# Conditioned hyperbolic transformer block: attention, MLP and Möbius residual additions

A Trainium2 kernel in Tile, and a series of changes to it. Each change is traced through the code, then its result is given.

At B = 128 and FF = 1,024 the kernel has 64 token tiles, handled as eight groups (`NSG` = 8) of G = 8 tiles, each group as four attention pairs, and `NJ` is 8. Python generators decide the code order: `attention_all` advances one active pair by one segment per step, while `follow()` advances the Möbius addition and MLP of the oldest finished group in `behind`. TensorE works in a PSUM pool of four one-bank slots plus one four-bank tile for the scores; VectorE and ScalarE drain the results, GpSimd helps to scale them once they are in SBUF, and DMA queues move the inputs and outputs. Semaphores for the data dependencies are generated, except between two TensorE instructions on one tile, which get queue order only, and a tile's slot is released only after all its accessors. A wait for a slot is harmless where the accessors that free it stand earlier in the code, and can close a circle where they stand later.

## The inputs

The reference program's inputs, by name, type and shape:

~~~text
x: float32 [128, 64, 256]
cond_1024: float32 [128, 256]
L0_cond_w_q: float32 [256, 256]
L0_cond_b_q: float32 [256]
L0_cond_w_k: float32 [256, 256]
L0_cond_b_k: float32 [256]
L0_cond_w_v: float32 [256, 256]
L0_cond_b_v: float32 [256]
L0_cond_w_o: float32 [256, 256]
L0_cond_b_o: float32 [256]
L0_cond_w_f1: float32 [256, 1024]
L0_cond_b_f1: float32 [1024]
L0_cond_w_f2: float32 [1024, 256]
L0_cond_b_f2: float32 [256]
L0_cond_w_ada: float32 [256, 1536]
L0_cond_b_ada: float32 [1536]
~~~

## The kernel

This version passes the check below.

~~~python
import math
from contextlib import ExitStack
import concourse.bass as bass
import concourse.tile as tile
from concourse import mybir
from concourse.masks import make_identity
from concourse._compat import with_exitstack
F32 = mybir.dt.float32
I32 = mybir.dt.int32
AF = mybir.ActivationFunctionType
ALU = mybir.AluOpType
AX = mybir.AxisListType
MAXT = 0.9999899864196777
A = math.atanh(MAXT)
EPS = 1e-7
EPS2 = EPS * EPS
LN_EPS = 1e-6
def _beta(a, b):
    return math.exp(math.lgamma(a) + math.lgamma(b) - math.lgamma(a + b))
@with_exitstack
def kernel_body(
    ctx: ExitStack,
    tc: tile.TileContext,
    x: bass.AP,
    cond: bass.AP,
    w_q: bass.AP,
    b_q: bass.AP,
    w_k: bass.AP,
    b_k: bass.AP,
    w_v: bass.AP,
    b_v: bass.AP,
    w_o: bass.AP,
    b_o: bass.AP,
    w_f1: bass.AP,
    b_f1: bass.AP,
    w_f2: bass.AP,
    b_f2: bass.AP,
    w_ada: bass.AP,
    b_ada: bass.AP,
    out: bass.AP,
):
    nc = tc.nc
    P = 128
    B, S, D = x.shape
    H = 16
    HD = D // H
    FF = w_f1.shape[1]
    NJ = FF // P
    NT = B * S // P
    G = min(8, NT)
    NSG = NT // G
    R = _beta(HD / 2, 0.5) / _beta(D / 2, 0.5)
    assert S == 64 and D == 256 and G % 4 == 0 and NT % G == 0
    assert math.sqrt(H) / R < 1.0
    const = ctx.enter_context(tc.tile_pool(name="const", bufs=1))
    xp = ctx.enter_context(tc.tile_pool(name="xp", bufs=4))
    big = ctx.enter_context(tc.tile_pool(name="big", bufs=2))
    wk = ctx.enter_context(tc.tile_pool(name="wk", bufs=2))
    sm = ctx.enter_context(tc.tile_pool(name="sm", bufs=2))
    ps = ctx.enter_context(tc.tile_pool(name="ps", bufs=4, space=bass.MemoryType.PSUM))
    ps_sc = ctx.enter_context(tc.tile_pool(name="ps_sc", bufs=1, space=bass.MemoryType.PSUM))
    def bank(name):
        return ps.tile([P, 512], F32, tag="bank", name=name)
    ident = const.tile([P, P], F32, tag="ident", name="ident")
    make_identity(nc, ident)
    ones = const.tile([P, 1], F32, tag="ones", name="ones")
    nc.vector.memset(ones, 1.0)
    par = const.tile([P, 2], F32, tag="par", name="par")
    nc.vector.tensor_reduce(
        par, ident.rearrange("p (g e s) -> p e g s", e=2, s=HD), AX.XY, ALU.add
    )
    x_t = x.rearrange("(i a) s d -> (a s) i d", a=2)
    out_t = out.rearrange("(i a) s d -> (a s) i d", a=2)
    def load_x(sg):
        t = xp.tile([P, G, D], F32, tag="x", name=f"x{sg}")
        for h in range(2):
            n = G // 2
            nc.sync.dma_start(
                out=t[:, h * n : (h + 1) * n, :],
                in_=x_t[:, sg * G + h * n : sg * G + (h + 1) * n, :],
            )
        return t
    x_first = load_x(0)
    adaT = const.tile([P, 8, B], F32, tag="adaT", name="adaT")
    gate = const.tile([B, 2, D], F32, tag="gate", name="gate")
    cond_sb = wk.tile([B, D], F32, tag="junk_a", name="cond_sb")
    nc.sync.dma_start(out=cond_sb, in_=cond)
    wada = []
    for c in range(2):
        t = wk.tile([P, 6 * D], F32, tag="u", name=f"wada{c}")
        nc.scalar.dma_start(out=t, in_=w_ada[c * P : (c + 1) * P, :])
        wada.append(t)
    badaT = sm.tile([P, 12], F32, tag="badaT", name="badaT", bufs=1)
    nc.sync.dma_start(out=badaT, in_=b_ada.rearrange("(m p) -> p m", p=P))
    bgate = wk.tile([B, 2, D], F32, tag="w", name="bgate")
    for k, c in enumerate((2, 5)):
        nc.sync.dma_start(
            out=bgate[:, k, :], in_=b_ada[c * D : (c + 1) * D].partition_broadcast(B)
        )
    condT = sm.tile([P, 2, B], F32, tag="condT", name="condT", bufs=1)
    cps = bank("cps")
    for c in range(2):
        nc.tensor.transpose(
            cps[:, c * B : (c + 1) * B], cond_sb[:, c * P : (c + 1) * P], ident[:B, :B]
        )
    nc.vector.tensor_copy(condT.rearrange("p c b -> p (c b)"), cps[:, : 2 * B])
    for m in range(8):
        col = m if m < 4 else m + 2
        aps = bank(f"aps{m}")
        for c in range(2):
            nc.tensor.matmul(
                aps[:, :B],
                lhsT=wada[c][:, col * P : (col + 1) * P],
                rhs=condT[:, c, :],
                start=(c == 0),
                stop=(c == 1),
            )
        one = 1.0 if m % 4 >= 2 else 0.0
        nc.vector.tensor_scalar(
            adaT[:, m, :], aps[:, :B], badaT[:, col : col + 1], one, ALU.add, ALU.add
        )
    gps = bank("gps")
    for k, col in enumerate((2, 5)):
        for c in range(2):
            nc.tensor.matmul(
                gps[:B, k * D : (k + 1) * D],
                lhsT=condT[:, c, :],
                rhs=wada[c][:, col * D : (col + 1) * D],
                start=(c == 0),
                stop=(c == 1),
            )
    nc.vector.tensor_tensor(
        gate.rearrange("b k d -> b (k d)"),
        gps[:B, :],
        bgate.rearrange("b k d -> b (k d)"),
        ALU.add,
    )
    wqkv = const.tile([P, 2, 3 * D], F32, tag="wqkv", name="wqkv")
    bqkv = const.tile([P, 3 * D], F32, tag="bqkv", name="bqkv")
    for k, (w, b) in enumerate(((w_q, b_q), (w_k, b_k), (w_v, b_v))):
        nc.scalar.dma_start(
            out=wqkv[:, :, k * D : (k + 1) * D], in_=w.rearrange("(c p) f -> p c f", p=P)
        )
        nc.sync.dma_start(out=bqkv[:, k * D : (k + 1) * D], in_=b.partition_broadcast(P))
    wo = const.tile([P, 2, D], F32, tag="wo", name="wo")
    nc.scalar.dma_start(out=wo, in_=w_o.rearrange("(c p) f -> p c f", p=P))
    bo = const.tile([P, D], F32, tag="bo", name="bo")
    nc.sync.dma_start(out=bo, in_=b_o.partition_broadcast(P))
    w1 = const.tile([P, 2, FF], F32, tag="w1", name="w1")
    nc.scalar.dma_start(out=w1, in_=w_f1.rearrange("(c p) f -> p c f", p=P))
    b1 = const.tile([P, NJ], F32, tag="b1", name="b1")
    nc.sync.dma_start(out=b1, in_=b_f1.rearrange("(j p) -> p j", p=P))
    w2 = const.tile([P, NJ, D], F32, tag="w2", name="w2")
    nc.scalar.dma_start(out=w2, in_=w_f2.rearrange("(j p) f -> p j f", p=P))
    b2 = const.tile([P, D], F32, tag="b2", name="b2")
    nc.sync.dma_start(out=b2, in_=b_f2.partition_broadcast(P))
    def small(tag, shape=None, bufs=None, dtype=F32):
        return sm.tile(shape or [P, G], dtype, tag=tag, name=tag, bufs=bufs)
    def rsqrt(o, ss, tag):
        shape = list(ss.shape)
        ih = small(tag + "i", shape, bufs=1, dtype=I32)
        nc.vector.tensor_scalar(ih, ss.bitcast(I32), 1, None, ALU.logical_shift_right)
        nc.vector.tensor_scalar(o.bitcast(I32), ih, -1.0, float(0x5F3759DF), ALU.mult, ALU.add)
        hx = small(tag + "h", shape, bufs=1)
        nc.vector.tensor_scalar(hx, ss, -0.5, None, ALU.mult)
        t = small(tag + "t", shape, bufs=1)
        for _ in range(3):
            nc.vector.tensor_tensor(t, o, o, ALU.mult)
            nc.vector.tensor_tensor(t, t, hx, ALU.mult)
            nc.vector.scalar_tensor_tensor(o, t, 1.5, o, ALU.add, ALU.mult)
    def clip_factor(o, ss, tag):
        t = small(tag, list(o.shape))
        nc.vector.tensor_scalar(t, ss, EPS2, None, ALU.max)
        r = small(tag + "r", list(o.shape))
        rsqrt(r, t, tag)
        nc.vector.tensor_scalar(o, r, A, 1.0, ALU.mult, ALU.min)
    def atanh16(n, tag):
        for k in range(4):
            yield
            a = small(tag + "at_a", bufs=1)
            nc.vector.tensor_scalar(a, n, -1.0, 1.0, ALU.mult, ALU.add)
            nc.vector.scalar_tensor_tensor(a, n, 1.0, a, ALU.add, ALU.mult)
            c = small(tag + "at_c", bufs=1)
            rsqrt(c, a, tag + "at_r")
            yield
            nc.vector.tensor_tensor(c, c, a, ALU.mult)
            nc.vector.tensor_scalar(c, c, 1.0, None, ALU.add)
            d = small(tag + "at_d", bufs=1)
            nc.vector.reciprocal(d, c)
            m = small(f"{tag}at_n{k}", bufs=1)
            nc.vector.tensor_tensor(m, n, d, ALU.mult)
            n = m
        yield
        n2 = small(tag + "at_n2", bufs=1)
        nc.vector.tensor_tensor(n2, n, n, ALU.mult)
        t = small(tag + "at_t", bufs=1)
        nc.vector.tensor_scalar(t, n2, 1.0 / 15, None, ALU.mult)
        for k in range(6, 0, -1):
            nc.vector.scalar_tensor_tensor(t, t, 1.0 / (2 * k + 1), n2, ALU.add, ALU.mult)
        o = small(tag + "at_o", bufs=1)
        nc.vector.scalar_tensor_tensor(o, t, 1.0, n, ALU.add, ALU.mult)
        return o
    def norm_scalars(src, tag):
        mv = small(tag + "mv", [P, G, 2], bufs=1)
        for i in range(G):
            st = small(tag + "st", [P, 6], bufs=4)
            nc.vector.bn_stats(st, src[:, i, :])
            nc.vector.bn_aggr(mv[:, i, :], st)
            if i % 2:
                yield
        mean, var = mv[:, :, 0], mv[:, :, 1]
        vv = small(tag + "vv", bufs=3)
        nc.vector.tensor_tensor(vv, mean, mean, ALU.mult)
        nc.vector.tensor_tensor(vv, vv, var, ALU.add)
        nc.vector.tensor_scalar(vv, vv, float(D), None, ALU.mult)
        ss = small(tag + "ns_ss", bufs=1)
        nc.vector.tensor_scalar(ss, vv, EPS2, None, ALU.max)
        rn = small(tag + "ns_rn", bufs=1)
        rsqrt(rn, ss, tag + "ns_r")
        yield
        n = small(tag + "ns_n", bufs=1)
        nc.vector.tensor_tensor(n, ss, rn, ALU.mult)
        nc.vector.tensor_scalar(n, n, MAXT, None, ALU.min)
        at = yield from atanh16(n, tag)
        c = small(tag + "ns_c", bufs=1)
        nc.vector.scalar_tensor_tensor(c, at, 16.0, rn, ALU.mult, ALU.mult)
        q = small(tag + "ns_q", bufs=1)
        nc.vector.tensor_tensor(q, c, c, ALU.mult)
        nc.vector.tensor_tensor(q, q, var, ALU.mult)
        nc.vector.tensor_scalar(q, q, LN_EPS, None, ALU.add)
        rq = small(tag + "ns_rq", bufs=1)
        rsqrt(rq, q, tag + "ns_r")
        yield
        s = small(tag + "s", bufs=3)
        nc.vector.tensor_tensor(s, c, rq, ALU.mult)
        o = small(tag + "o", bufs=3)
        nc.vector.scalar_tensor_tensor(o, mean, -1.0, s, ALU.mult, ALU.mult)
        return s, o, vv
    def mobius_scalars(x2, w2s, p2, xpd, tag):
        yield
        fw = small("mo_fw", bufs=1)
        clip_factor(fw, w2s, "mo_cf")
        yield
        m2 = small("mo_m2", bufs=1)
        nc.vector.tensor_tensor(m2, fw, fw, ALU.mult)
        nc.vector.tensor_tensor(m2, m2, p2, ALU.mult)
        nc.vector.tensor_scalar(m2, m2, EPS2, None, ALU.max)
        rn = small("mo_rn", bufs=1)
        rsqrt(rn, m2, "mo_r")
        n = small("mo_n", bufs=1)
        nc.vector.tensor_tensor(n, m2, rn, ALU.mult)
        th = small("mo_th", bufs=1)
        nc.scalar.activation(th, n, AF.Tanh)
        yield
        k = small("mo_k", bufs=1)
        nc.vector.tensor_tensor(k, th, rn, ALU.mult)
        nc.vector.tensor_tensor(k, k, fw, ALU.mult)
        y2 = small("mo_y2", bufs=1)
        nc.vector.tensor_tensor(y2, k, k, ALU.mult)
        nc.vector.tensor_tensor(y2, y2, p2, ALU.mult)
        yield
        xy = small("mo_xy", bufs=1)
        nc.vector.tensor_tensor(xy, k, xpd, ALU.mult)
        t1 = small("mo_t1", bufs=1)
        nc.vector.scalar_tensor_tensor(t1, xy, 2.0, y2, ALU.mult, ALU.add)
        den = small("mo_den", bufs=1)
        nc.vector.tensor_tensor(den, x2, y2, ALU.mult)
        nc.vector.scalar_tensor_tensor(den, xy, 2.0, den, ALU.mult, ALU.add)
        nc.vector.tensor_scalar(den, den, 1.0, EPS, ALU.add, ALU.max)
        rd = small("mo_rd", bufs=1)
        nc.vector.reciprocal(rd, den)
        a = small(tag + "a")
        nc.vector.scalar_tensor_tensor(a, t1, 1.0, rd, ALU.add, ALU.mult)
        b = small(tag + "b")
        nc.vector.tensor_scalar(b, x2, -1.0, 1.0, ALU.mult, ALU.add)
        nc.vector.tensor_tensor(b, b, k, ALU.mult)
        nc.vector.tensor_tensor(b, b, rd, ALU.mult)
        return a, b
    def modulated(src, i, s, o, bi, m, tag, nss):
        xn = wk.tile([P, 2, D], F32, tag="xn", name=f"xn{tag}")
        for t in range(2):
            nc.gpsimd.tensor_scalar(
                xn[:, t, :], src[:, i + t, :], s[:, i + t : i + t + 1], o[:, i + t : i + t + 1],
                ALU.mult, ALU.add,
            )
        tp = bank(f"tp{tag}")
        for c in range(2):
            for t in range(2):
                nc.tensor.transpose(
                    tp[:, c * 256 + t * P : c * 256 + (t + 1) * P],
                    xn[:, t, c * P : (c + 1) * P],
                    ident,
                )
        y = wk.tile([P, 2, 256], F32, tag=f"y{m}", name=f"y{tag}", bufs=1 + m // 4)
        y4 = y.rearrange("p c (b s) -> p c b s", s=S)
        sc = adaT[:, m + 2 : m + 4, bi : bi + 4].unsqueeze(3).to_broadcast([P, 2, 4, S])
        sh = adaT[:, m : m + 2, bi : bi + 4].unsqueeze(3).to_broadcast([P, 2, 4, S])
        nc.vector.tensor_tensor(
            y4, tp.rearrange("p (c b s) -> p c b s", c=2, s=S), sc, ALU.mult
        )
        nc.gpsimd.tensor_tensor(y4, y4, sh, ALU.add)
        ysq = wk.tile([P, 2, 256], F32, tag="sq", name=f"ysq{tag}")
        nc.scalar.activation(ysq, y, AF.Square)
        np_ = bank(f"np{tag}")
        for t in range(2):
            for c in range(2):
                nc.tensor.matmul(
                    np_[:, t : t + 1],
                    lhsT=ysq[:, c, t * P : (t + 1) * P],
                    rhs=ones,
                    start=(c == 0),
                    stop=(c == 1),
                )
        nc.vector.tensor_copy(nss, np_[:, :2])
        return y
    def gated(w, i, k, p, x_row, w2c, p2c, xpc, tag):
        gp = bank(f"g{tag}")
        for t in range(2):
            sel = wk.tile([B, 2, S], F32, tag="sel", name=f"sel{tag}{t}")
            b0 = 2 * (i + t)
            nc.gpsimd.tensor_copy(
                sel, ident[:B, b0 : b0 + 2].unsqueeze(2).to_broadcast([B, 2, S])
            )
            nc.tensor.matmul(
                gp[:, t * D : (t + 1) * D],
                lhsT=sel.rearrange("b a s -> b (a s)"),
                rhs=gate[:, k, :],
                start=True,
                stop=True,
            )
        nc.vector.tensor_tensor(p, w, gp.rearrange("p (t d) -> p t d", t=2), ALU.mult)
        for t in range(2):
            j1 = wk.tile([P, D], F32, tag="junk_a", name=f"j1{tag}{t}")
            nc.scalar.activation(j1, w[:, t, :], AF.Square, accum_out=w2c[:, t : t + 1])
            j2 = wk.tile([P, D], F32, tag="junk_a", name=f"j2{tag}{t}")
            nc.scalar.activation(j2, p[:, t, :], AF.Square, accum_out=p2c[:, t : t + 1])
            j3 = wk.tile([P, D], F32, tag="junk_v", name=f"j3{tag}{t}")
            nc.vector.scalar_tensor_tensor(
                j3, x_row[:, t, :], 1.0, p[:, t, :], ALU.mult, ALU.mult,
                accum_out=xpc[:, t : t + 1],
            )
    def attention_start(sg, xs):
        s, o, x2 = yield from norm_scalars(xs, "n1")
        return xs, s, o, x2
    def attention_pair(sg, pr, state):
        xs, s, o, x2, pg, w2c, p2c, xpc = state
        if True:
            i = 2 * pr
            gi = sg * G + i
            tag = f"a{gi}"
            nss = small("nss1", [P, 2])
            yT = modulated(xs, i, s, o, 2 * gi, 0, tag, nss)
            fy = small("fy1", [P, 2])
            clip_factor(fy, nss, "cf1")
            yield
            u = wk.tile([P, 2, 3 * D], F32, tag="u", name=f"u{tag}")
            vps = bank(f"v{tag}")
            for t in range(2):
                qk = bank(f"qk{tag}{t}")
                for c in range(2):
                    nc.tensor.matmul(
                        qk,
                        lhsT=yT[:, c, t * P : (t + 1) * P],
                        rhs=wqkv[:, c, 0:512],
                        start=(c == 0),
                        stop=(c == 1),
                    )
                for c in range(2):
                    nc.tensor.matmul(
                        vps[:, t * D : (t + 1) * D],
                        lhsT=yT[:, c, t * P : (t + 1) * P],
                        rhs=wqkv[:, c, 512:768],
                        start=(c == 0),
                        stop=(c == 1),
                    )
                nc.vector.scalar_tensor_tensor(
                    u[:, t, 0:512], qk, fy[:, t : t + 1], bqkv[:, 0:512], ALU.mult, ALU.add
                )
            for t in range(2):
                nc.vector.scalar_tensor_tensor(
                    u[:, t, 512:768], vps[:, t * D : (t + 1) * D], fy[:, t : t + 1],
                    bqkv[:, 512:768], ALU.mult, ALU.add,
                )
            yield
            usq = wk.tile([P, 6, H, HD], F32, tag="usq", name=f"usq{tag}", bufs=1)
            nc.scalar.activation(
                usq.rearrange("p a h e -> p (a h e)"), u.rearrange("p t f -> p (t f)"), AF.Square
            )
            hs = small("hs", [P, 6, H], bufs=1)
            nc.vector.tensor_reduce(hs, usq, AX.X, ALU.add)
            us = small("us", [P, 6])
            nc.vector.tensor_reduce(us, hs, AX.X, ALU.add)
            nc.vector.tensor_scalar(us, us, EPS2, None, ALU.max)
            nc.vector.tensor_scalar(hs, hs, EPS2, None, ALU.max)
            ru = small("ru", [P, 6])
            rsqrt(ru, us, "ru")
            rh = small("rh", [P, 6, H], bufs=1)
            rsqrt(rh, hs, "rh")
            nc.vector.tensor_scalar(us, ru, R * A, R, ALU.mult, ALU.min)
            g = small("g", [P, 6, H])
            nc.vector.scalar_tensor_tensor(
                g, rh, A, us.unsqueeze(2).to_broadcast([P, 6, H]), ALU.mult, ALU.min
            )
            ve = wk.tile([P, 2, H, HD + 1], F32, tag="ve", name=f"ve{tag}", bufs=3)
            nc.gpsimd.memset(ve[:, :, :, HD : HD + 1], R)
            for t in range(2):
                uq = u[:, t, 0:512].rearrange("p (a e) -> p a e", e=HD)
                gq = g[:, 3 * t : 3 * t + 2, :].rearrange("p a h -> p (a h)")
                nc.gpsimd.tensor_tensor(
                    uq, uq, gq.unsqueeze(2).to_broadcast([P, 2 * H, HD]), ALU.mult
                )
                nc.gpsimd.tensor_tensor(
                    ve[:, t, :, 0:HD],
                    u[:, t, 512:768].rearrange("p (h e) -> p h e", e=HD),
                    g[:, 3 * t + 2, :].unsqueeze(2).to_broadcast([P, H, HD]),
                    ALU.mult,
                )
            yield
            kT = wk.tile([P, 2, 2, P], F32, tag="kT", name=f"kT{tag}")
            qx = wk.tile([P, 2, 2, 2, P], F32, tag="qx", name=f"qx{tag}", bufs=1)
            for t in range(2):
                tq = bank(f"tq{tag}{t}")
                for c in range(4):
                    nc.tensor.transpose(
                        tq[:, c * P : (c + 1) * P], u[:, t, c * P : (c + 1) * P], ident
                    )
                tq4 = tq.rearrange("p (a f s) -> p a f s", a=2, f=2)
                for e in range(2):
                    nc.scalar.activation(
                        qx[:, t, :, e, :], tq4[:, 0], AF.Copy, scale=par[:, e : e + 1]
                    )
                nc.scalar.copy(kT[:, t], tq4[:, 1])
            yield
            sc = ps_sc.tile([P, 4, 2, 2, 2, S], F32, tag="sc", name=f"sc{tag}")
            for t in range(2):
                for hf in range(2):
                    for b in range(2):
                        for rg in range(4):
                            rows = slice(32 * rg, 32 * rg + 32)
                            toks = slice(S * b, S * b + S)
                            nc.tensor.matmul(
                                sc[toks, rg, t, hf],
                                lhsT=kT[rows, t, hf, toks],
                                rhs=qx[rows, t, hf, :, toks],
                                start=True,
                                stop=True,
                            )
            pt = wk.tile([P, 4, 2, 2, 2, S], F32, tag="pt", name=f"pt{tag}", bufs=1)
            nc.scalar.activation(
                pt.rearrange("p r t f e s -> p (r t f e s)"),
                sc.rearrange("p r t f e s -> p (r t f e s)"),
                AF.Exp,
                scale=1.0 / math.sqrt(HD),
            )
            yield
            z = wk.tile([P, 2, H, HD], F32, tag="z", name=f"z{tag}", bufs=1)
            for t in range(2):
                av = bank(f"av{tag}{t}")
                avh = av[:, : H * (HD + 1)].rearrange("p (h e) -> p h e", e=HD + 1)
                for h in range(H):
                    hf, rg, e = h // 8, (h % 8) // 2, h % 2
                    for b in range(2):
                        toks = slice(S * b, S * b + S)
                        nc.tensor.matmul(
                            avh[toks, h, :],
                            lhsT=pt[toks, rg, t, hf, e, :],
                            rhs=ve[toks, t, h, :],
                            start=True,
                            stop=True,
                        )
                rd = small("rd", [P, H, 1])
                nc.vector.reciprocal(rd, avh[:, :, HD : HD + 1])
                nc.vector.tensor_tensor(
                    z[:, t], avh[:, :, 0:HD], rd.to_broadcast([P, H, HD]), ALU.mult
                )
            yield
            tz = bank(f"tz{tag}")
            zf = z.rearrange("p t h e -> p t (h e)")
            for c in range(2):
                for t in range(2):
                    nc.tensor.transpose(
                        tz[:, c * 256 + t * P : c * 256 + (t + 1) * P],
                        zf[:, t, c * P : (c + 1) * P],
                        ident,
                    )
            zT = wk.tile([P, 2, 256], F32, tag="zT", name=f"zT{tag}")
            nc.scalar.copy(zT.rearrange("p c s -> p (c s)"), tz)
            yield
            wps = bank(f"w{tag}")
            for t in range(2):
                for c in range(2):
                    nc.tensor.matmul(
                        wps[:, t * D : (t + 1) * D],
                        lhsT=zT[:, c, t * P : (t + 1) * P],
                        rhs=wo[:, c, :],
                        start=(c == 0),
                        stop=(c == 1),
                    )
            w = wk.tile([P, 2, D], F32, tag="w", name=f"w{tag}")
            nc.vector.tensor_tensor(
                w, wps.rearrange("p (t d) -> p t d", t=2),
                bo.unsqueeze(1).to_broadcast([P, 2, D]), ALU.add,
            )
            gated(
                w, gi, 0, pg[:, i : i + 2, :], xs[:, i : i + 2, :],
                w2c[:, i : i + 2], p2c[:, i : i + 2], xpc[:, i : i + 2], tag,
            )
    def attention_finish(sg, state):
        xs, s, o, x2, pg, w2c, p2c, xpc = state
        a, b = yield from mobius_scalars(x2, w2c, p2c, xpc, "m1")
        for i in range(G):
            ax = wk.tile([P, D], F32, tag="ax", name=f"ax{sg}_{i}")
            if i % 2 == 0:
                yield
            nc.gpsimd.tensor_scalar(ax, xs[:, i, :], a[:, i : i + 1], 1.0, ALU.mult, ALU.mult)
            nc.vector.scalar_tensor_tensor(
                pg[:, i, :], pg[:, i, :], b[:, i : i + 1], ax, ALU.mult, ALU.add
            )
        return pg
    def mlp_start(sg, xs, x1):
        s, o, x2 = yield from norm_scalars(x1, "n2")
        pg = big.tile([P, G, D], F32, tag="p2", name=f"p2_{sg}", bufs=1)
        return xs, x1, s, o, x2, pg, small("w2d"), small("p2d"), small("xpd")
    def mlp_quad(sg, qd, state):
        xs, x1, s, o, x2, pg, w2c, p2c, xpc = state
        if True:
            i0 = 4 * qd
            tag = f"m{sg * G + i0}"
            nss = small("nss2", [P, 4])
            ys = [
                modulated(
                    x1, i0 + 2 * k, s, o, 2 * (sg * G + i0 + 2 * k), 4, f"{tag}{k}",
                    nss[:, 2 * k : 2 * k + 2],
                )
                for k in range(2)
            ]
            fy = small("fy2", [P, 4])
            clip_factor(fy, nss, "cf2")
            yield
            fb = bank(f"fb{tag}")
            for t in range(4):
                nc.tensor.matmul(
                    fb[:, t * P : (t + 1) * P],
                    lhsT=fy[:, t : t + 1].to_broadcast([P, P]),
                    rhs=ident,
                    start=True,
                    stop=True,
                )
            yT = wk.tile([P, 2, 512], F32, tag="yT", name=f"yT{tag}")
            for k in range(2):
                nc.vector.tensor_tensor(
                    yT[:, :, k * 256 : (k + 1) * 256],
                    ys[k],
                    fb[:, k * 256 : (k + 1) * 256].unsqueeze(1).to_broadcast([P, 2, 256]),
                    ALU.mult,
                )
            yield
            hT = []
            hacc = wk.tile([P, 512], F32, tag="hacc", name=f"hacc{tag}")
            for j in range(NJ):
                hp = bank(f"hp{tag}{j}")
                for c in range(2):
                    nc.tensor.matmul(
                        hp,
                        lhsT=w1[:, c, j * P : (j + 1) * P],
                        rhs=yT[:, c, :],
                        start=(c == 0),
                        stop=(c == 1),
                    )
                hj = wk.tile([P, 512], F32, tag="hT", name=f"hT{tag}{j}", bufs=NJ + 2)
                nc.scalar.activation(hj, hp, AF.Identity, bias=b1[:, j : j + 1])
                hT.append(hj)
                if j % 2:
                    yield
                if j == 0:
                    nc.gpsimd.tensor_tensor(hacc, hj, hj, ALU.mult)
                else:
                    hq = wk.tile([P, 512], F32, tag="hq", name=f"hq{tag}{j}")
                    nc.scalar.activation(hq, hj, AF.Square)
                    nc.gpsimd.tensor_tensor(hacc, hacc, hq, ALU.add)
            hn = bank(f"hn{tag}")
            for t in range(4):
                nc.tensor.matmul(
                    hn[:, t : t + 1],
                    lhsT=hacc[:, t * P : (t + 1) * P],
                    rhs=ones,
                    start=True,
                    stop=True,
                )
            fh = small("fh", [P, 4])
            clip_factor(fh, hn[:, 0:4], "cf3")
            for k in range(2):
                yield
                i = i0 + 2 * k
                fp = bank(f"f{tag}{k}")
                for t in range(2):
                    tt = 2 * k + t
                    for j in range(NJ):
                        nc.tensor.matmul(
                            fp[:, t * D : (t + 1) * D],
                            lhsT=hT[j][:, tt * P : (tt + 1) * P],
                            rhs=w2[:, j, :],
                            start=(j == 0),
                            stop=(j == NJ - 1),
                        )
                f = wk.tile([P, 2, D], F32, tag="w", name=f"ff{tag}{k}")
                for t in range(2):
                    tt = 2 * k + t
                    nc.vector.scalar_tensor_tensor(
                        f[:, t, :], fp[:, t * D : (t + 1) * D], fh[:, tt : tt + 1], b2,
                        ALU.mult, ALU.add,
                    )
                gated(
                    f, sg * G + i, 1, pg[:, i : i + 2, :], x1[:, i : i + 2, :],
                    w2c[:, i : i + 2], p2c[:, i : i + 2], xpc[:, i : i + 2], f"{tag}{k}",
                )
    def mlp_finish(sg, state):
        xs, x1, s, o, x2, pg, w2c, p2c, xpc = state
        a, b = yield from mobius_scalars(x2, w2c, p2c, xpc, "m2")
        for i in range(G):
            ax = wk.tile([P, D], F32, tag="ax", name=f"bx{sg}_{i}")
            if i % 2 == 0:
                yield
            nc.vector.scalar_tensor_tensor(
                ax, x1[:, i, :], a[:, i : i + 1], xs[:, i, :], ALU.mult, ALU.add
            )
            nc.vector.scalar_tensor_tensor(
                pg[:, i, :], pg[:, i, :], b[:, i : i + 1], ax, ALU.mult, ALU.add
            )
            if i % 4 == 3:
                g0 = sg * G + i - 3
                nc.sync.dma_start(out=out_t[:, g0 : g0 + 4, :], in_=pg[:, i - 3 : i + 1, :])
    SKEW = 1
    state, mstate = {}, {}
    xt = {0: x_first}
    def start(sg):
        if sg + 1 < NSG:
            xt[sg + 1] = load_x(sg + 1)
        state[sg] = yield from attention_start(sg, xt[sg])
    def finish_and_mlp(sg):
        yield from attention_finish(sg, state[sg])
        st = yield from mlp_start(sg, xt[sg], state[sg][4])
        for qd in range(G // 4):
            yield
            yield from mlp_quad(sg, qd, st)
        yield from mlp_finish(sg, st)
    def attention_all(behind):
        active, prep = [], start(0)
        n = tick = 0
        while n < NSG * (G // 2) or active:
            if n < NSG * (G // 2) and tick % SKEW == 0:
                sg, pr = divmod(n, G // 2)
                if pr == 0:
                    for _ in prep:
                        pass
                    while behind and behind[0][0] <= sg - 2:
                        follow()
                    pg = big.tile([P, G, D], F32, tag="x1", name=f"x1_{sg}")
                    state[sg] += (pg, small("w2c"), small("p2c"), small("xpc"))
                    prep = None
                    if sg + 1 < NSG:
                        prep = start(sg + 1)
                active.append((sg, pr, attention_pair(sg, pr, state[sg])))
                n += 1
            for entry in list(active):
                sg, pr, gen = entry
                if not step(gen):
                    active.remove(entry)
                    if pr == G // 2 - 1:
                        behind.append((sg, finish_and_mlp(sg)))
                yield
            if prep is not None:
                step(prep)
            tick += 1
    def step(gen):
        return next(gen, "end") != "end"
    def follow():
        if behind and not step(behind[0][1]):
            behind.pop(0)
    behind = []
    att = attention_all(behind)
    while step(att):
        for _ in range(2):
            follow()
    while behind:
        follow()
_INS = ["x", "cond_1024"] + [
    "L0_cond_" + n
    for n in (
        "w_q b_q w_k b_k w_v b_v w_o b_o w_f1 b_f1 w_f2 b_f2 w_ada b_ada".split()
    )
]
def kernel(**inputs):
    import numpy as _np
    import concourse.bacc as _bacc
    import concourse.tile as _tile
    from concourse import mybir as _mybir
    from concourse.bass_utils import run_bass_kernel_spmd as _run
    nc = _bacc.Bacc("TRN2", target_bir_lowering=False, num_devices=1)
    arrays, args = {}, []
    for name in _INS:
        a = _np.ascontiguousarray(inputs[name])
        arrays[f"in_{name}_dram"] = a
        args.append(
            nc.dram_tensor(
                f"in_{name}_dram", a.shape, _mybir.dt.from_np(a.dtype), kind="ExternalInput"
            ).ap()
        )
    shape = tuple(inputs["x"].shape)
    args.append(nc.dram_tensor("out_0_dram", shape, _mybir.dt.float32, kind="ExternalOutput").ap())
    with _tile.TileContext(nc) as tc:
        kernel_body(tc, *args)
    r = _run(nc, [arrays], core_ids=[0])
    return r.results[0]["out_0_dram"]
~~~

## The check

Each version is built for the chip and then run in the instruction-level simulator with its race detector on. The run must end, and the outputs must be finite and agree with the reference within bounds. A version can fail by a data race (a PSUM bank conflict among them), a semaphore race, a deadlock, NaN or inf, wrong values, a read of memory that it has not written, or a refusal by the build. The simulator fills memory that was never written with NaN and refuses most reads of bytes that still belong to an earlier tile. Tile gives a tile its slot at its first write; tiles of one tag take their slots in the order in which the code first writes them, while other ready work may be reordered; a deadlock over slots is found when the kernel is built.

## Change 1, to the kernel above

~~~diff
--- before.py
+++ after.py
@@ -201,7 +201,7 @@
         nc.vector.scalar_tensor_tensor(o, t, 1.0, n, ALU.add, ALU.mult)
         return o
     def norm_scalars(src, tag):
-        mv = small(tag + "mv", [P, G, 2], bufs=1)
+        mv = small(tag + "mv", [P, G, 2])
         for i in range(G):
             st = small(tag + "st", [P, 6], bufs=4)
             nc.vector.bn_stats(st, src[:, i, :])
@@ -209,7 +209,7 @@
             if i % 2:
                 yield
         mean, var = mv[:, :, 0], mv[:, :, 1]
-        vv = small(tag + "vv", bufs=3)
+        vv = small(tag + "vv")
         nc.vector.tensor_tensor(vv, mean, mean, ALU.mult)
         nc.vector.tensor_tensor(vv, vv, var, ALU.add)
         nc.vector.tensor_scalar(vv, vv, float(D), None, ALU.mult)
@@ -231,9 +231,9 @@
         rq = small(tag + "ns_rq", bufs=1)
         rsqrt(rq, q, tag + "ns_r")
         yield
-        s = small(tag + "s", bufs=3)
+        s = small(tag + "s")
         nc.vector.tensor_tensor(s, c, rq, ALU.mult)
-        o = small(tag + "o", bufs=3)
+        o = small(tag + "o")
         nc.vector.scalar_tensor_tensor(o, mean, -1.0, s, ALU.mult, ALU.mult)
         return s, o, vv
     def mobius_scalars(x2, w2s, p2, xpd, tag):
@@ -341,7 +341,8 @@
             )
     def attention_start(sg, xs):
         s, o, x2 = yield from norm_scalars(xs, "n1")
-        return xs, s, o, x2
+        pg = big.tile([P, G, D], F32, tag="x1", name=f"x1_{sg}")
+        return xs, s, o, x2, pg, small("w2c"), small("p2c"), small("xpc")
     def attention_pair(sg, pr, state):
         xs, s, o, x2, pg, w2c, p2c, xpc = state
         if True:
@@ -401,7 +402,7 @@
             nc.vector.scalar_tensor_tensor(
                 g, rh, A, us.unsqueeze(2).to_broadcast([P, 6, H]), ALU.mult, ALU.min
             )
-            ve = wk.tile([P, 2, H, HD + 1], F32, tag="ve", name=f"ve{tag}", bufs=3)
+            ve = wk.tile([P, 2, H, HD + 1], F32, tag="ve", name=f"ve{tag}")
             nc.gpsimd.memset(ve[:, :, :, HD : HD + 1], R)
             for t in range(2):
                 uq = u[:, t, 0:512].rearrange("p (a e) -> p a e", e=HD)
@@ -409,7 +410,7 @@
                 nc.gpsimd.tensor_tensor(
                     uq, uq, gq.unsqueeze(2).to_broadcast([P, 2 * H, HD]), ALU.mult
                 )
-                nc.gpsimd.tensor_tensor(
+                nc.vector.tensor_tensor(
                     ve[:, t, :, 0:HD],
                     u[:, t, 512:768].rearrange("p (h e) -> p h e", e=HD),
                     g[:, 3 * t + 2, :].unsqueeze(2).to_broadcast([P, H, HD]),
@@ -429,7 +430,7 @@
                     nc.scalar.activation(
                         qx[:, t, :, e, :], tq4[:, 0], AF.Copy, scale=par[:, e : e + 1]
                     )
-                nc.scalar.copy(kT[:, t], tq4[:, 1])
+                nc.vector.tensor_copy(kT[:, t], tq4[:, 1])
             yield
             sc = ps_sc.tile([P, 4, 2, 2, 2, S], F32, tag="sc", name=f"sc{tag}")
             for t in range(2):
@@ -630,7 +631,7 @@
             if i % 4 == 3:
                 g0 = sg * G + i - 3
                 nc.sync.dma_start(out=out_t[:, g0 : g0 + 4, :], in_=pg[:, i - 3 : i + 1, :])
-    SKEW = 1
+    SKEW = 4
     state, mstate = {}, {}
     xt = {0: x_first}
     def start(sg):
@@ -653,10 +654,6 @@
                 if pr == 0:
                     for _ in prep:
                         pass
-                    while behind and behind[0][0] <= sg - 2:
-                        follow()
-                    pg = big.tile([P, G, D], F32, tag="x1", name=f"x1_{sg}")
-                    state[sg] += (pg, small("w2c"), small("p2c"), small("xpc"))
                     prep = None
                     if sg + 1 < NSG:
                         prep = start(sg + 1)
~~~

The change sets `SKEW` to 4, trims `vv`, `s`, `o` and `ve` to two slots, doubles `mv`, moves two attention operations to VectorE, allocates `x1` in `attention_start`, and drops the catch-up loop over `behind`. Two things are to be checked: whether each `x1` slot can be freed by `mlp_finish` before group `sg + 2` needs it, and whether two `n1vv` slots cover every group awaiting `mobius_scalars`.

With `SKEW = 4` pair n runs its eight segments in ticks 4n to 4n + 7, so two pairs are active and a tick has two steps. Group `sg - 2` enters `behind` in tick 16·sg − 13. The first `gated` of group `sg` comes in tick 16·sg + 7, which is 40 steps or 80 `follow()` calls later. `finish_and_mlp` has 49 yields, hence 50 steps, and a group's 32 attention steps bring 64 calls, so no older group is still queued. The last `x1` read of `sg - 2` therefore stands in the code before the write that takes its slot.

The prep generator advances once per tick and writes `vv` in its fifth step, so group `sg + 1` writes it at the end of tick 16·sg + 4. That slot is group `sg - 1`'s, which entered `behind` in tick 16·sg + 3 and has had 8 calls. Its last read of `x2` is in step 5, so two slots cover it.

A `ve` tile lives from segment 3 to segment 6, ticks 4n + 2 to 4n + 5, so two slots suffice. Every slot wait points back in the code.

Verdict: it passes the check.

Result: the version passed the check.

## Change 2, to the kernel above

~~~diff
--- before.py
+++ after.py
@@ -409,7 +409,7 @@
                 nc.gpsimd.tensor_tensor(
                     uq, uq, gq.unsqueeze(2).to_broadcast([P, 2 * H, HD]), ALU.mult
                 )
-                nc.gpsimd.tensor_tensor(
+                nc.vector.tensor_tensor(
                     ve[:, t, :, 0:HD],
                     u[:, t, 512:768].rearrange("p (h e) -> p h e", e=HD),
                     g[:, 3 * t + 2, :].unsqueeze(2).to_broadcast([P, H, HD]),
@@ -429,7 +429,7 @@
                     nc.scalar.activation(
                         qx[:, t, :, e, :], tq4[:, 0], AF.Copy, scale=par[:, e : e + 1]
                     )
-                nc.scalar.copy(kT[:, t], tq4[:, 1])
+                nc.vector.tensor_copy(kT[:, t], tq4[:, 1])
             yield
             sc = ps_sc.tile([P, 4, 2, 2, 2, S], F32, tag="sc", name=f"sc{tag}")
             for t in range(2):
@@ -630,7 +630,7 @@
             if i % 4 == 3:
                 g0 = sg * G + i - 3
                 nc.sync.dma_start(out=out_t[:, g0 : g0 + 4, :], in_=pg[:, i - 3 : i + 1, :])
-    SKEW = 1
+    SKEW = 2
     state, mstate = {}, {}
     xt = {0: x_first}
     def start(sg):
@@ -680,7 +680,7 @@
     behind = []
     att = attention_all(behind)
     while step(att):
-        for _ in range(2):
+        for _ in range(1):
             follow()
     while behind:
         follow()
~~~

The change moves the `ve` product and the `kT` copy to VectorE, sets `SKEW` to 2, and calls `follow()` once per attention step. Two things are to be checked: whether group `sg - 2` is already in `behind` when the catch-up loop runs for group `sg`, and whether each `x1` slot has its last reader in `mlp_finish` emitted before the `gated` call that next writes that slot.

With `SKEW = 2` pair n runs in ticks 2n to 2n + 7, so four pairs are active and a group takes eight ticks. Group `sg` starts in tick 8·sg. The last pair of group `sg - 2`, number 4·sg − 5, ends in tick 8·sg − 3 and appends its entry there. Group `sg - 3` was driven to its end by the loop in tick 8·sg − 8. So `behind[0][0] <= sg - 2` finds exactly group `sg - 2`, for the last group as for any other.

That entry has 50 steps. Ticks 8·sg − 3 to 8·sg − 1 have four steps each, which give it 12 `follow()` calls, and the loop emits the other 38, down to the last `x1[:, i, :]` read in `mlp_finish`. Pair 4·sg reaches `gated` only in its eighth segment, tick 8·sg + 7. The write that takes the slot thus stands after every accessor of the tile that leaves it.

`vv` of group `sg + 1` is written in tick 8·sg + 4 and takes the slot of the same finished group. A `ve` tile spans four ticks, so two of its three slots are in use.

Verdict: it passes the check.

Result: the version passed the check.

## Change 3, to the kernel above

~~~diff
--- before.py
+++ after.py
@@ -65,6 +65,10 @@
     make_identity(nc, ident)
     ones = const.tile([P, 1], F32, tag="ones", name="ones")
     nc.vector.memset(ones, 1.0)
+    half = const.tile([P, 1], F32, tag="half", name="half")
+    nc.vector.memset(half, 0.5)
+    mhalf = const.tile([P, 1], F32, tag="mhalf", name="mhalf")
+    nc.vector.memset(mhalf, -0.5)
     par = const.tile([P, 2], F32, tag="par", name="par")
     nc.vector.tensor_reduce(
         par, ident.rearrange("p (g e s) -> p e g s", e=2, s=HD), AX.XY, ALU.add
@@ -156,14 +160,16 @@
     nc.sync.dma_start(out=b2, in_=b_f2.partition_broadcast(P))
     def small(tag, shape=None, bufs=None, dtype=F32):
         return sm.tile(shape or [P, G], dtype, tag=tag, name=tag, bufs=bufs)
+    def power(o, i, e):
+        nc.gpsimd.tensor_tensor(o, i, e.to_broadcast(list(i.shape)), ALU.pow)
     def rsqrt(o, ss, tag):
         shape = list(ss.shape)
-        ih = small(tag + "i", shape, bufs=1, dtype=I32)
+        ih = small(tag + "i", shape, dtype=I32)
         nc.vector.tensor_scalar(ih, ss.bitcast(I32), 1, None, ALU.logical_shift_right)
         nc.vector.tensor_scalar(o.bitcast(I32), ih, -1.0, float(0x5F3759DF), ALU.mult, ALU.add)
-        hx = small(tag + "h", shape, bufs=1)
+        hx = small(tag + "h", shape)
         nc.vector.tensor_scalar(hx, ss, -0.5, None, ALU.mult)
-        t = small(tag + "t", shape, bufs=1)
+        t = small(tag + "t", shape)
         for _ in range(3):
             nc.vector.tensor_tensor(t, o, o, ALU.mult)
             nc.vector.tensor_tensor(t, t, hx, ALU.mult)
~~~

The change adds the constants `half` and `mhalf`, defines a helper `power` that nothing calls, and gives the three scratch tiles of `rsqrt` two slots each. Two things are to be checked: whether the enlarged `sm` and `const` pools still fit in SBUF beside the other pools, and whether every `rsqrt` call reads only scratch that the same call has written.

Each slot is rounded up to 32 bytes per partition. At B = 128 and FF = 1,024, `const` takes 36,512 bytes, 64 of them for `half` and `mhalf`. `xp` takes 4 × 8,192 = 32,768, `big` 3 × 8,192 = 24,576, and `wk` 109,952, of which `hT` alone is 10 × 2,048. Together that is 203,808. The Trainium skill's page "SBUF — State Buffer" puts the usable space at about 208 KiB, so about 9,000 bytes are left for `sm`, the last SBUF pool.

With single scratch slots `sm` needs 8,736 bytes. `rsqrt` is called under ten tags whose three scratch tiles round to 32 bytes each, 960 bytes, and under `rh` with three of [P, 6, H], 3 × 384 = 1,152. Two slots each add those 2,112 again, which makes 10,848. That exceeds the about 9,000 left.

Within `rsqrt`, `ih`, `hx` and `t` are each written before they are read in the same call, and a second slot does not alter this. The data flow is right, but the pool cannot be placed, so the build refuses the kernel.

Verdict: the build refuses it.

Result: the version was refused by the build.

~~~text
ValueError: Not enough space for pool "sm" with 10.59375 kb per partition, max_allocated=0 in MemoryType.SB. There was 8.8125 kb per partition left
  Pool allocated at kernel.py:59
  line 718, in kernel: kernel_body(tc, *args)
~~~

## Change 4, on top of change 2

~~~diff
--- before.py
+++ after.py
@@ -238,32 +238,32 @@
         return s, o, vv
     def mobius_scalars(x2, w2s, p2, xpd, tag):
         yield
-        fw = small("mo_fw", bufs=1)
+        fw = small("mo_fw")
         clip_factor(fw, w2s, "mo_cf")
         yield
-        m2 = small("mo_m2", bufs=1)
+        m2 = small("mo_m2")
         nc.vector.tensor_tensor(m2, fw, fw, ALU.mult)
         nc.vector.tensor_tensor(m2, m2, p2, ALU.mult)
         nc.vector.tensor_scalar(m2, m2, EPS2, None, ALU.max)
-        rn = small("mo_rn", bufs=1)
+        rn = small("mo_rn")
         rsqrt(rn, m2, "mo_r")
-        n = small("mo_n", bufs=1)
+        n = small("mo_n")
         nc.vector.tensor_tensor(n, m2, rn, ALU.mult)
-        th = small("mo_th", bufs=1)
+        th = small("mo_th")
         nc.scalar.activation(th, n, AF.Tanh)
         yield
-        k = small("mo_k", bufs=1)
+        k = small("mo_k")
         nc.vector.tensor_tensor(k, th, rn, ALU.mult)
         nc.vector.tensor_tensor(k, k, fw, ALU.mult)
-        y2 = small("mo_y2", bufs=1)
+        y2 = small("mo_y2")
         nc.vector.tensor_tensor(y2, k, k, ALU.mult)
         nc.vector.tensor_tensor(y2, y2, p2, ALU.mult)
         yield
-        xy = small("mo_xy", bufs=1)
+        xy = small("mo_xy")
         nc.vector.tensor_tensor(xy, k, xpd, ALU.mult)
-        t1 = small("mo_t1", bufs=1)
+        t1 = small("mo_t1")
         nc.vector.scalar_tensor_tensor(t1, xy, 2.0, y2, ALU.mult, ALU.add)
-        den = small("mo_den", bufs=1)
+        den = small("mo_den")
         nc.vector.tensor_tensor(den, x2, y2, ALU.mult)
         nc.vector.scalar_tensor_tensor(den, xy, 2.0, den, ALU.mult, ALU.add)
         nc.vector.tensor_scalar(den, den, 1.0, EPS, ALU.add, ALU.max)
@@ -401,7 +401,7 @@
             nc.vector.scalar_tensor_tensor(
                 g, rh, A, us.unsqueeze(2).to_broadcast([P, 6, H]), ALU.mult, ALU.min
             )
-            ve = wk.tile([P, 2, H, HD + 1], F32, tag="ve", name=f"ve{tag}", bufs=3)
+            ve = wk.tile([P, 2, H, HD + 1], F32, tag="ve", name=f"ve{tag}")
             nc.gpsimd.memset(ve[:, :, :, HD : HD + 1], R)
             for t in range(2):
                 uq = u[:, t, 0:512].rearrange("p (a e) -> p a e", e=HD)
@@ -630,7 +630,7 @@
             if i % 4 == 3:
                 g0 = sg * G + i - 3
                 nc.sync.dma_start(out=out_t[:, g0 : g0 + 4, :], in_=pg[:, i - 3 : i + 1, :])
-    SKEW = 2
+    SKEW = 4
     state, mstate = {}, {}
     xt = {0: x_first}
     def start(sg):
@@ -680,7 +680,7 @@
     behind = []
     att = attention_all(behind)
     while step(att):
-        for _ in range(1):
+        for _ in range(2):
             follow()
     while behind:
         follow()
~~~

The change gives most `mo_` tiles of `mobius_scalars` two slots, cuts `ve` from three slots to two, sets `SKEW` to 4, and calls `follow()` twice per attention step. Two things are to be checked: whether at most two attention pairs hold a `ve` tile between its memset and the `av` matmuls, and whether the catch-up loop frees the `x1` slot that group `sg` takes.

With `SKEW = 4` pair n runs its eight segments in ticks 4n to 4n + 7. The memset and the products that fill `ve` are in segment 3, tick 4n + 2, and the `av` matmuls are in segment 6, tick 4n + 5. The next pair's memset comes in tick 4n + 6. One `ve` tile is live at a time, so two slots cover the pairs.

Group `sg - 2` enters `behind` in tick 16·sg − 13. Until group `sg` starts there are 13 ticks of two steps and two `follow()` calls per step, 52 calls against the 50 steps of `finish_and_mlp`. Its predecessor had 64 calls before it, so nothing older is queued. The entry is already gone when the loop tests `behind[0][0] <= sg - 2`, and its `x1` slot is free in code order well before `gated` writes the new tile in tick 16·sg + 7.

Only `behind[0]` is advanced, so one `mobius_scalars` runs at a time and second `mo_` slots only loosen waits. Ten of them add 320 bytes to `sm`, while the dropped `ve` slot returns 2,176.

Verdict: it passes the check.

Result: the version passed the check.

## Change 5, on top of change 2

~~~diff
--- before.py
+++ after.py
@@ -191,19 +191,19 @@
             nc.vector.tensor_tensor(m, n, d, ALU.mult)
             n = m
         yield
-        n2 = small(tag + "at_n2", bufs=1)
+        n2 = small("at_n2")
         nc.vector.tensor_tensor(n2, n, n, ALU.mult)
-        t = small(tag + "at_t", bufs=1)
+        t = small("at_t")
         nc.vector.tensor_scalar(t, n2, 1.0 / 15, None, ALU.mult)
         for k in range(6, 0, -1):
             nc.vector.scalar_tensor_tensor(t, t, 1.0 / (2 * k + 1), n2, ALU.add, ALU.mult)
-        o = small(tag + "at_o", bufs=1)
+        o = small("at_o")
         nc.vector.scalar_tensor_tensor(o, t, 1.0, n, ALU.add, ALU.mult)
         return o
     def norm_scalars(src, tag):
-        mv = small(tag + "mv", [P, G, 2], bufs=1)
+        mv = small(tag + "mv", [P, G, 2])
         for i in range(G):
-            st = small(tag + "st", [P, 6], bufs=4)
+            st = small("bnst", [P, 6], bufs=4)
             nc.vector.bn_stats(st, src[:, i, :])
             nc.vector.bn_aggr(mv[:, i, :], st)
             if i % 2:
@@ -401,7 +401,7 @@
             nc.vector.scalar_tensor_tensor(
                 g, rh, A, us.unsqueeze(2).to_broadcast([P, 6, H]), ALU.mult, ALU.min
             )
-            ve = wk.tile([P, 2, H, HD + 1], F32, tag="ve", name=f"ve{tag}", bufs=3)
+            ve = wk.tile([P, 2, H, HD + 1], F32, tag="ve", name=f"ve{tag}")
             nc.gpsimd.memset(ve[:, :, :, HD : HD + 1], R)
             for t in range(2):
                 uq = u[:, t, 0:512].rearrange("p (a e) -> p a e", e=HD)
@@ -630,7 +630,7 @@
             if i % 4 == 3:
                 g0 = sg * G + i - 3
                 nc.sync.dma_start(out=out_t[:, g0 : g0 + 4, :], in_=pg[:, i - 3 : i + 1, :])
-    SKEW = 2
+    SKEW = 4
     state, mstate = {}, {}
     xt = {0: x_first}
     def start(sg):
@@ -680,7 +680,7 @@
     behind = []
     att = attention_all(behind)
     while step(att):
-        for _ in range(1):
+        for _ in range(2):
             follow()
     while behind:
         follow()
~~~

The change shares the `at_n2`, `at_t`, `at_o` and `bnst` tags between both norms, doubles `mv`, cuts `ve` to two slots, sets `SKEW` to 4, and calls `follow()` twice per step. Two things are to be checked: whether the interleaved `n1` and `n2` generators can take the shared slots in code order without a circular wait, and whether two `ve` slots cover the pairs in flight.

After the last `yield` in `atanh16`, `n2`, `t` and `o` are written and read in one stretch. The reader of `o`, `nc.vector.scalar_tensor_tensor(c, at, 16.0, rn, ALU.mult, ALU.mult)`, follows in `norm_scalars` before its next `yield`. A generator is thus never suspended with one of these tiles live. A `bnst` tile is written by `bn_stats` and read by `bn_aggr` on the next line, again with no `yield` between. `mv` does live across yields, but its tags stay `n1mv` and `n2mv`, and each is used by one generator at a time. Every shared slot is dead in code order before the other norm takes it, so the waits point only backwards.

With `SKEW = 4` pair n writes `ve` in segment 3, tick 4n + 2, and reads it last in segment 6, tick 4n + 5. Pair n + 1 writes in tick 4n + 6, so one tile is live against two slots.

For `x1`, group `sg - 2` gets 13 × 2 × 2 = 52 `follow()` calls for its 50 steps before group `sg` starts, and the catch-up loop stands behind that.

Verdict: it passes the check.

Result: the version passed the check.
